# A change to a kernel

A Trainium2 kernel in raw Bass. Each change is traced through the code before it is run; then its result is given, and at the end why.

## The inputs

From the reference program:

~~~python
kernel_name = 'mk_macaron_d2_jaxref_r8_4b9b11'
~~~

The reference program's inputs, by name, type and shape:

~~~text
L0_attn_x: float32 [8, 512, 128]
L0_attn_ln1_g: float32 [128]
L0_attn_ln1_b: float32 [128]
L0_attn_ln2_g: float32 [128]
L0_attn_ln2_b: float32 [128]
L0_attn_Wq: float32 [128, 128]
L0_attn_bq: float32 [128]
L0_attn_Wk: float32 [128, 128]
L0_attn_bk: float32 [128]
L0_attn_Wv: float32 [128, 128]
L0_attn_bv: float32 [128]
L0_attn_Wi: float32 [128, 1]
L0_attn_bi: float32 [1]
L0_attn_Wf: float32 [128, 1]
L0_attn_bf: float32 [1]
L0_attn_Wo: float32 [128, 128]
L0_attn_bo: float32 [128]
L0_attn_W1: float32 [128, 384]
L0_attn_b1: float32 [384]
L0_attn_W2: float32 [384, 128]
L0_attn_b2: float32 [128]
L0_ffn_norm_w: float32 [128]
L0_ffn_w1: float32 [512, 128]
L0_ffn_w3: float32 [512, 128]
L0_ffn_w2: float32 [128, 512]
L0_ffn_gate_w: float32 [8, 128]
L0_ffn_a1: float32 [8, 16, 128]
L0_ffn_b1: float32 [8, 512, 16]
L0_ffn_a3: float32 [8, 16, 128]
L0_ffn_b3: float32 [8, 512, 16]
L0_ffn_a2: float32 [8, 16, 512]
L0_ffn_b2: float32 [8, 128, 16]
L1_attn_Wk: float32 [128, 128]
L1_attn_Wq: float32 [128, 128]
L1_attn_Wv: float32 [128, 128]
L1_attn_Wa: float32 [128, 128]
L1_attn_Wb: float32 [128, 128]
L1_ffn_centroids: float32 [8, 128]
L1_ffn_ln_g: float32 [8, 128]
L1_ffn_ln_b: float32 [8, 128]
L1_ffn_w1: float32 [8, 128, 512]
L1_ffn_b1: float32 [8, 512]
L1_ffn_w2: float32 [8, 512, 128]
L1_ffn_b2: float32 [8, 128]
~~~

## The kernel

This version passes the check below. Parts that the changes do not touch are left out, as marked.

~~~python
from contextlib import ExitStack
import numpy as np
import concourse.bass as bass
from concourse import mybir
F32 = mybir.dt.float32
F32R = mybir.dt.float32r
BF16 = mybir.dt.bfloat16
I32 = mybir.dt.int32
ALU = mybir.AluOpType
ACT = mybir.ActivationFunctionType
AX = mybir.AxisListType.X
P = 128
T = 4
S = P * T
NCH = 8
E = 8
R = 16
J = 4
# ... lines 19 to 29 stand in the diff
        self.sem, self.k = sem, per_chunk
    def __call__(self, g, n=None, ago=0):
        v = g * self.k + ((self.k if n is None else n) - ago * self.k)
        return self.sem, (max(v, 0) if isinstance(v, int) else v)
# ... lines 34 to 36 left out
        self.gs, self.stage = c + count * stage, stage
def step(s, count, unit, lanes, call, stage, body, i=None):
# ... lines 39 to 43 left out
def pipeline(eng, count, unit, lanes, call, stage, body, first=0, skip=0, early=()):
    args = (count, unit, lanes, call, stage, body)
    first = max(lanes, unit, first)
    rounds = (count - first) // unit
    for s in range(skip, first):
        step(s, *args)
    if rounds > 0:
        with eng.Fori(0, rounds) as i:
            for s in range(first, first + unit):
                step(s, *args, i)
    for s in range(first + unit * rounds, count + lanes - 1):
        for at, run in early:
            if at == s:
                run()
        step(s, *args)
def build(nc, d, out):
    with ExitStack() as ctx:
        def sb(name, shape, dt=F32):
            return ctx.enter_context(nc.sbuf_tensor(name, shape, dt))
        def sem(name, per_chunk=1):
            return Sem(ctx.enter_context(nc.semaphore(name)), per_chunk)
        def tok(ap):
            return ap.rearrange("p (t d) -> p t d", t=T)
        bank = [ctx.enter_context(nc.psum_tensor(f"bank{i}", [P, S], F32)) for i in range(8)]
        x = sb("x", [P, NCH * T, P])
        ident = sb("ident", [P, P]); ident_bf = sb("ident_bf", [P, P], BF16)
# ... lines 70 to 81 left out
        wak = sb("wak", [P, P]); gmat = sb("gmat", [P, P]); wuT = sb("wuT", [P, P])
# ... lines 83 to 90 stand in the diff
        lg = sb("lg", [P, T, E]); lg2 = sb("lg2", [P, T, E]); gt = sb("gt", [P, T, E]); pr = sb("pr", [P, T, E])
        mx = sb("mx", [P, 4, T]); dlt = sb("dlt", [P, T]); th = sb("th", [P, T]); wts = sb("wts", [P, T])
# ... lines 93 to 97 left out
        sil = [sb(f"sil{i}", [P, S]) for i in range(2)]
        act_ = [[sb(f"act{s}{i}", [P, S]) for i in range(2)] for s in range(2)]
# ... lines 100 to 103 left out
        hT, gi, gf, go = tT, sil[0], sil[1], act_[0][0]
        iv, num, den, oaT = act_[0][1], act_[1][0], act_[1][1], gab[0][1]
        denc = sb("denc", [P, 2, T])
# ... lines 107 to 136 stand in the diff
        tick = sb("tick", [P, 1]); held = sb("held", [P, 3])
        with nc.sbuf_tensor("split", [P, 29 * S], F32R) as split:
# ... lines 139 to 141 left out
            a1s, a3s = (tuple(split[:, 8 * S + (k + i) * P:8 * S + (k + i + 1) * P] for k in range(2)) for i in (0, 2))
# ... lines 143 to 149 stand in the diff
        loads = whole(
            ("wif", wif), ("wv", wv), ("wo", wo), ("wm1", wm1),
            ("bm1", bm1), ("wm2", wm2), ("wk_l1", wk_l1), ("wq_l1", wq_l1), ("wv_l1", wv_l1), ("waT", waT), ("wbT", wbT),
# ... lines 153 to 164 stand in the diff
        scale_steps, normed, transposed = sem("scale_steps", 2), sem("normed"), sem("transposed")
# ... lines 166 to 183 left out
        top1_steps, top1_done, alpha_arg, alpha_tanh, alpha_ready = (
            sem("top1_steps", 4), sem("top1_done"), sem("alpha_arg"), sem("alpha_tanh"), sem("alpha_ready"))
# ... lines 186 to 201 stand in the diff
        sc_ready, max_done, nmax_done, exp_done, pT_ready, pT_saved = (
# ... lines 203 to 206 left out
        LAST = [STEPS.index((j, 1)) + 1 for j in range(J)]
        BH1, BH3, BV, BOUT, BMISC = (0, 1), (2, 3), (4, 5), 6, 7
# ... lines 209 to 216 stand in the diff
            if stage in (-1, len(STAGES) - 1) or STAGES[stage][0] == "l1f" or STAGES[stage + 1][0] == "l1a":
                return 0
            return 2 if STAGES[stage][0] == "l0f" and STAGES[stage + 1][0] == "l0a" else 1
        def run_stage(eng, stage, bodies):
            def args(n):
                kind, call = STAGES[n]
                return NCH, UNIT[kind], LANES[kind], call, n, bodies[kind]
# ... lines 224 to 244 stand in the diff
            return ch.stage == 0 and isinstance(ch.c, int) and ch.c == 0
        def xc(ch):
# ... lines 247 to 253 stand in the diff
            xd = d["x"].rearrange("(n p) d -> p n d", p=P)
            sp.dma_start(x[:, 0:T, :], xd[:, 0:T, :]).then_inc(x0_loaded.sem, 16)
            for dst, src in ffn_loads:
                sp.dma_start(dst, src).then_inc(ffn_loaded.sem, 16)
# ... lines 258 to 312 stand in the diff
                for c in range(NCH):
                    sp.wait_ge(*x_done(c + NCH * (len(STAGES) - 1)))
                    store(c)
            sp.wait_ge(x_stored.sem, 16 * NCH)
        @block.tensor
        def _(pe):
            mm, tr = nc.tensor.matmul, nc.tensor.transpose
# ... lines 320 to 324 left out
            def mm3(dst, w, m, start, stop, **more):
                mm(dst, w[0], m[0], start=start, stop=False, **more)
                mm(dst, w[0], m[1], start=False, stop=False, **more)
                return mm(dst, w[1], m[0], start=False, stop=stop, **more)
            def products():
# ... lines 330 to 338 stand in the diff
                        return
# ... lines 340 to 478 left out
            def route(st, pre, srt):
# ... lines 480 to 487 left out
                if pre is not None:
                    pe.wait_ge(*normed(pre.gs))
                    pe.wait_ge(*xnT_saved(pre.g, ago=1))
                    transpose4(6, lambda t: yn4[pre.p][:, t, :]).then_inc(transposed.sem, 1)
                if srt is not None:
                    pe.wait_ge(*top1_done(g))
# ... lines 494 to 528 stand in the diff
                    if main is None:
# ... lines 530 to 567 left out
            for stage, (kind, call) in enumerate(STAGES):
# ... lines 569 to 571 left out
                run_stage(pe, stage, {"l0f": l0_ffn, "l0a": l0_attn, "l1f": route, "l1a": l1_attn})
                if kind == "l1f":
# ... lines 574 to 581 stand in the diff
            act.wait_ge(ffn_loaded.sem, 16 * len(ffn_loads))
            def products():
                act.wait_ge(weights_loaded.sem, 16 * len(loads))
                act.wait_ge(prod_ready.sem, 2)
# ... lines 586 to 591 stand in the diff
                    if main is None:
# ... lines 593 to 596 left out
                    af(sil[(k - 1) % 2][:, :], bank[BH1[STEPS[k - 1][0] % 2]][:, :], ACT.Silu).then_inc(silu_done.sem, 1)
# ... lines 598 to 677 left out
            def route(st, pre, srt):
# ... lines 679 to 682 left out
                if srt is not None:
                    act.wait_ge(*alpha_arg(srt.g))
                    act.wait_ge(*alpha_ready(srt.g, ago=1))
                    af(alt[:, :], ala[:, :], ACT.Tanh, scale=0.5).then_inc(alpha_tanh.sem, 1)
                if pre is not None:
                    act.wait_ge(*factors(pre.g))
                    for t in range(T):
# ... lines 690 to 708 stand in the diff
                        return
# ... lines 710 to 734 left out
                if pre is not None:
                    act.wait_ge(*v_ready(pre.g))
                    af(fl(vu[pre.p]), bank[7][:, :], ACT.Copy).then_inc(v_saved.sem, 1)
            for stage, (kind, call) in enumerate(STAGES):
                before_stage(act, stage)
                run_stage(act, stage, {"l0f": l0_ffn, "l0a": l0_attn, "l1f": route, "l1a": l1_attn})
                if kind == "l1f":
# ... lines 742 to 748 stand in the diff
            bc = lambda ap: ap.unsqueeze(2).to_broadcast([P, T, E])
            def aggregate(g, halves, tmp, meanvar, done, ready, squares):
                even, odd = (lambda n: halves[:, :, n]), (lambda n: halves[:, :, 3 + n])
                dve.wait_ge(*done(g, 1))
                v.tensor_tensor(tmp[:, 0, :], even(1), odd(1), ALU.add)
                v.tensor_tensor(tmp[:, 1, :], even(1), odd(1), ALU.subtract)
                v.tensor_tensor(tmp[:, 2, :], even(2), odd(2), ALU.add).then_inc(done.sem, 1)
# ... lines 756 to 796 left out
            def l0_ffn(st, pre, main, tail):
# ... lines 798 to 811 left out
                def top2(s):
# ... lines 813 to 815 left out
                    def link(ins, n):
                        ins.then_inc(top2_steps.sem, 1)
                        dve.wait_ge(*top2_steps(g, n))
# ... lines 819 to 878 left out
            def l0_attn(st, pre, gat, nrm, up, dn):
# ... lines 880 to 924 left out
                if dn is not None:
                    dve.wait_ge(*mback_ready(dn.g))
                    dve.wait_ge(*z_added(dn.g))
                    v.tensor_tensor(xc(dn), tok(bank[4][:, :]), xc(dn), ALU.add).then_inc(x_done.sem, 1)
                statistics(st, EPS_LN)
            def route(st, pre, srt):
                normalise(pre, 3, False, scattered[pre.p](pre.h, ago=1) if pre is not None else None)
                if pre is not None:
                    p = pre.p % 2
                    dve.wait_ge(*x_done(pre.gs, ago=2))
# ... lines 935 to 941 stand in the diff
                        ins.then_inc(top1_steps.sem, 1)
                        dve.wait_ge(*top1_steps(g, n))
# ... lines 944 to 950 left out
                    v.tensor_tensor(ala[:, :], mx[:, 0, :], inv[p][:, :], ALU.mult).then_inc(alpha_arg.sem, 1)
# ... lines 952 to 958 stand in the diff
                    dve.wait_ge(*top1_done(g))
                    v.tensor_tensor(pos[:, :, :], bank[5][:, 0:T * E].rearrange("p (t e) -> p t e", t=T),
# ... lines 961 to 972 stand in the diff
            def tables(call):
                def link(ins, n):
# ... lines 975 to 986 stand in the diff
                                     ALU.is_ge), 6)
                v.tensor_reduce(tab[:, 0, :], past[:, :, :], AX, ALU.add)
# ... lines 989 to 1013 stand in the diff
                dve.wait_ge(*fetched[ch.p](ch.h))
# ... lines 1015 to 1018 left out
                last.then_inc(arrived.sem, 1)
                dve.wait_ge(*arrived(ch.g))
# ... lines 1021 to 1056 left out
            for stage, (kind, call) in enumerate(STAGES):
                if kind == "l1f":
                    dve.wait_ge(*routing_constants(0))
                    v.tensor_copy(nxt[:, :], region[:, :]).then_inc(routing_reset.sem, 1)
                    dve.wait_ge(*routing_reset(call))
                run_stage(dve, stage, {"l0f": l0_ffn, "l0a": l0_attn, "l1f": route, "l1a": l1_attn})
# ... lines 1063 to 1072 stand in the diff
            pool.wait_ge(zeroed.sem, 1)
            pool.affine_select(out=ident[:, :], in_=ident[:, :], compare_op=ALU.not_equal, fill=1.0, base=0,
                               pattern=[[-1, P]], channel_multiplier=1).then_inc(constants.sem, 1)
            pool.memset(neghalf[:, :], -0.5).then_inc(constants.sem, 1)
            pool.wait_ge(constants.sem, 1)
            pool.tensor_copy(ident_bf[:, :], ident[:, :]).then_inc(constants.sem, 1)
# ... lines 1079 to 1129 left out
            def l0_attn(st, pre, gat, nrm, up, dn):
# ... lines 1131 to 1137 left out
                if gat is not None:
                    g = gat.g
                    pool.wait_ge(*scan_steps(g))
                    pool.wait_ge(*gates_saved(g))
# ... lines 1142 to 1170 stand in the diff
                                   pattern=[[1, P]], channel_multiplier=-1).then_inc(routing_constants.sem, 1)
# ... lines 1172 to 1188 stand in the diff
    i = {n: np.asarray(a) for n, a in inputs.items()}
# ... lines 1190 to 1218 left out
~~~

## The check

Each version is built for the chip and then run in the instruction-level simulator with its race detector on. The run must end, and the outputs must be finite and agree with the reference within bounds. A version can fail by a data race, a semaphore race, a deadlock, NaN or inf, wrong values, a read of memory that it has not written, or a refusal by the build. The simulator fills memory that was never written with NaN and refuses most reads of bytes that still belong to an earlier tile.

## Change 1, to the kernel above

~~~diff
--- before.py
+++ after.py
@@ -19,11 +19,13 @@
 JM = 3
 EPS_LN, EPS_RMS, EPS_DEN = 1e-5, 1e-6, 1e-6
 LORA, LEAK = 2.0, 0.01
-REGION = NCH * S + P
-NT = NCH * S // P + E
+QT = 2
+Q = QT * P
+REGION = NCH * S + Q
+NT = NCH * S // Q + E - 1
 EXTRA = E * REGION
-NROWS = EXTRA + E * P
-W = P + 1
+NROWS = EXTRA + E * Q
+ZROWS = 16
 STAGES = [("l0f", 0), ("l0a", 0), ("l0f", 1), ("l1f", 0), ("l1a", 0), ("l1f", 1)]
 class Sem:
     def __init__(self, sem, per_chunk=1):
@@ -83,8 +85,7 @@
         cen = sb("cen", [P, E]); lng = sb("lng", [P, E]); lnb = sb("lnb", [P, E])
         stats = sb("stats", [P, T, 6]); part = sb("part", [P, 4, T]); mv = [sb(f"mv{i}", [P, T, 2]) for i in range(2)]
         sc = [sb(f"sc{i}", [P, 4, T]) for i in range(2)]
-        yw = [sb(f"yw{i}", [P, T, W]) for i in range(4)]
-        yn4 = [w[:, :, 0:P] for w in yw]
+        yn4 = [sb(f"yw{i}", [P, T, P]) for i in range(4)]
         yn = yn4[:2]
         ys = [sb(f"ys{i}", [P, T, P]) for i in range(2)]
         tT = [sb(f"tT{i}", [P, S]) for i in range(2)]
@@ -107,30 +108,25 @@
         z, h2, h2T = sb("z", [P, T, P]), sb("h2", [P, T, P]), gab[1][0]
         mpre, mlk, msq, moT = mT[0] + mT[1][:1], wT[0] + wT[1][:1], ua + ud[:1], oT
         stats2 = sb("stats2", [P, T, 6]); mv2 = sb("mv2", [P, T, 2]); part2 = sb("part2", [P, 4, T]); sc2 = sb("sc2", [P, 2, T])
-        lower = sb("lower", [P, P]); ones = sb("ones", [P, P]); zrow = sb("zrow", [P, 2 * E, W])
-        token_i = sb("token_i", [P, NCH * T + 2 * E], I32); token = sb("token", [P, NCH * T + 2 * E])
+        lower = sb("lower", [P, P]); ones = sb("ones", [P, P]); zrow = sb("zrow", [P, ZROWS * P])
         region = sb("region", [P, E]); one8 = sb("one8", [P, E]); tile_i = sb("tile_i", [P, NT], I32)
         tile_no = sb("tile_no", [P, NT])
         xnT = tT
-        oh1 = [sb(f"oh1{i}", [P, T, E]) for i in range(2)]
+        oh1 = sb("oh1c", [P, NCH * T, E])
         inv = [sb(f"inv{i}", [P, T]) for i in range(2)]; invs = sb("invs", [P, T]); ala = sb("ala", [P, T]); alt = sb("alt", [P, T])
         alpha = sb("alpha", [P, NCH * T])
         nxt = sb("nxt", [P, E])
-        pos = sb("pos", [P, T, E]); slot = sb("slot", [P, T]); slot_i = [sb(f"slot_i{i}", [P, T], I32) for i in range(4)]
+        pos = sb("pos", [P, T, E]); slot = sb("slot", [P, NCH * T]); row_i = sb("row_i", [P, NCH * T], I32)
+        lead = sb("lead", [P, E]); shift = sb("shift", [P, E]); moved = sb("moved", [P, NCH * T, E]); move = sb("move", [P, NCH * T])
+        slot_i = sb("slot_i", [P, NCH * T], I32)
         cnt = sb("cnt", [P, E]); cnt_i = sb("cnt_i", [P, E], I32); nt_i = sb("nt_i", [P, E], I32); ntf = sb("ntf", [P, E])
         ends = sb("ends", [P, E]); jump = sb("jump", [P, E]); past = sb("past", [P, NT, E]); hop = sb("hop", [P, NT, E])
         tab = sb("tab", [P, 2, NT]); tab_e = sb("tab_e", [P, NT], I32); tab_row = sb("tab_row", [P, NT], I32)
-        pad_i = sb("pad_i", [P, E], I32)
         rf = [sb(f"rf{i}", [P, 2, T]) for i in range(2)]
-        eb2b = sb("eb2b", [P, E, P])
-        xin = [sb(f"xin{i}", [P, W]) for i in range(4)]
-        xlT = [sb(f"xlT{i}", [P, P]) for i in range(2)]
-        hb, hbT = sil, [act_[0][0], act_[0][1]]
-        ob = [sb(f"ob{i}", [P, P]) for i in range(4)]
-        ids = [sb(f"ids{i}", [P, 1], I32) for i in range(4)]
+        eb2b = sb("eb2b", [P, E, P]); eb1r = sb("eb1r", [E * J, P]); eb1T = sb("eb1T", [P, E, J])
         got = [yn4[2], yn4[3]]
-        rows_in = nc.dram_tensor("rows_in", [NROWS, W], F32, kind="Internal").ap()
-        rows_out = nc.dram_tensor("rows_out", [NCH * S + 2 * E * P, P], F32, kind="Internal").ap()
+        rows_in = nc.dram_tensor("rows_in", [NROWS, P], F32, kind="Internal").ap()
+        rows_out = nc.dram_tensor("rows_out", [NT * Q, P], F32, kind="Internal").ap()
         yT, zT, pr_, pT = tT, mT[0], [act_[0][0], act_[0][1]], [act_[1][0], act_[1][1]]
         vu = [z, h2]
         mxr = sb("mxr", [P, 2]); nmx = sb("nmx", [P, 2]); rs = sb("rs", [P, 2]); rsi = sb("rsi", [P, T])
@@ -143,7 +139,11 @@
             ts = [parts(9), parts(11)]
             uas = [[parts(13 + 8 * p + 2 * i) for i in range(2)] for p in range(2)]
             uds = [[parts(17 + 8 * p + 2 * i) for i in range(2)] for p in range(2)]
-        e1 = sb("e1", [P, E, J * P]); e2 = sb("e2", [P, E, J, P]); eb1b = sb("eb1b", [P, E, J * P])
+        xin = [sb(f"xin{i}", [P, QT, P]) for i in range(4)]
+        xlT = [sb(f"xlT{i}", [P, Q]) for i in range(2)]
+        e1 = [sb(f"e1{i}", [P, J * P]) for i in range(3)]; e2 = [sb(f"e2{i}", [P, J, P]) for i in range(3)]
+        hT_e = [sb(f"hT_e{i}", [P, J, Q]) for i in range(2)]
+        ob = [sb(f"ob{i}", [P, QT, P]) for i in range(4)]
         whole = lambda *pairs: [(t[tuple([slice(None)] * len(d[n].shape))], d[n]) for n, t in pairs]
         ffn_loads = whole(("normw", normw), ("gate", gate), ("a1", a1), ("a3", a3), ("b1", b1), ("w1", w1), ("b3", b3),
                           ("w3", w3), ("a2", a2), ("w2", w2), ("b2", b2))
@@ -153,12 +153,10 @@
             ("cen", cen), ("lng", lng), ("lnb", lnb))
         loads += [(vecs[:, 0:7], d["vecs"]), (bif[:, :], d["bif"].to_broadcast([P, 2])),
                   (eb2b[:, :, :].rearrange("p e d -> p (e d)"), d["eb2"].to_broadcast([P, E * P]))]
-        late_loads = whole(("e1", e1), ("e2", e2)) + [
-            (eb1b[:, :, :].rearrange("p e f -> p (e f)"), d["eb1"].to_broadcast([P, E * J * P]))]
-        ffn_loaded, weights_loaded, late_loaded = sem("ffn_loaded"), sem("weights_loaded"), sem("late_loaded")
+        ffn_loaded, weights_loaded, bias_loaded = sem("ffn_loaded"), sem("weights_loaded"), sem("bias_loaded")
         x0_loaded, x_loaded, x_stored = sem("x0_loaded"), sem("x_loaded"), sem("x_stored")
         zeroed, constants = sem("zeroed"), sem("constants", 4 + E)
-        routing_constants = sem("routing_constants", 6 + E)
+        routing_constants = sem("routing_constants", 4 + E)
         prod_ready, prod_saved, scaled, spread, weight_high, weight_low = (
             sem("prod_ready"), sem("prod_saved"), sem("scaled"), sem("spread"), sem("weight_high"), sem("weight_low"))
         x_done, bn_done, stats_ready = sem("x_done"), sem("bn_done", 4), sem("stats_ready")
@@ -186,16 +184,16 @@
         rank_ready, rank_read, row_steps, rows_ready = (
             sem("rank_ready"), sem("rank_read"), sem("row_steps", 3), sem("rows_ready"))
         scattered = [sem(f"scattered{i}", 16 * T) for i in range(4)]
-        fetched = [sem(f"fetched{i}", 16) for i in range(2)]
+        fetched = [sem(f"fetched{i}", 16 * T) for i in range(2)]
         arrived = sem("arrived")
-        carried_s, carried_o, ids_ready = sem("carried_s"), sem("carried_o"), sem("ids_ready")
+        rows_zeroed, gathered = sem("rows_zeroed"), sem("gathered")
         routing_reset, inv_steps = sem("routing_reset"), sem("inv_steps", 2)
-        numbered, factors = sem("numbered"), sem("factors")
-        ends_ready, tab_steps, tabs_ready = sem("ends_ready"), sem("tab_steps", 8), sem("tabs_ready")
-        extra_zeroed, padded = sem("extra_zeroed", 16), sem("padded", 16 * E)
+        factors = sem("factors")
+        tab_steps, tabs_ready, move_steps, moved_ready = sem("tab_steps", 8), sem("tabs_ready"), sem("move_steps", 4), sem("moved_ready")
         tile_in = [sem(f"tile_in{i}", 16) for i in range(4)]
-        tile_T, xlT_saved, hid_ready, hb_ready, hbT_ready, hbT_saved, o_ready, ob_ready = (
-            sem(n) for n in ("tile_T", "xlT_saved", "hid_ready", "hb_ready", "hbT_ready", "hbT_saved", "o_ready", "ob_ready"))
+        wts_in = [sem(f"wts_in{i}", 32) for i in range(3)]
+        tile_T, xlT_saved, hid_ready, relu_act, relu_dve, o_ready, ob_ready = (
+            sem("tile_T"), sem("xlT_saved"), sem("hid_ready", 2), sem("relu_act", 2), sem("relu_dve", 2), sem("o_ready"), sem("ob_ready"))
         tile_out = [sem(f"tile_out{i}", 16) for i in range(4)]
         yT_saved, zT_ready, zT_saved, v_ready, v_saved = (
             sem("yT_saved"), sem("zT_ready"), sem("zT_saved"), sem("v_ready"), sem("v_saved"))
@@ -209,8 +207,6 @@
         SPLITS = [(a1s, a1, 1.0), (a3s, a3, 1.0), (w1s, w1, 1.0), (b1s, b1, LORA), (w3s, w3, 1.0), (b3s, b3, LORA)]
         CALLS = sum(kind == "l1f" for kind, _ in STAGES)
         AFTER = {n + 1 for n, (kind, _) in enumerate(STAGES) if kind == "l1f"}
-        def expert_of(eng, tile):
-            return eng.value_load(tab_e[0:1, bass.ds(tile.c, 1)], min_val=0, max_val=E - 1)
         LANES = {"l0f": 4, "l0a": 6, "l1f": 3, "l1a": 3}
         UNIT = {"l0f": 2, "l0a": 2, "l1f": 4, "l1a": 2}
         def steps_early(stage):
@@ -224,21 +220,20 @@
             n = steps_early(stage)
             end = NCH + LANES[STAGES[stage][0]] - 1
             early = [(end - n + k, lambda k=k: step(k, *args(stage + 1))) for k in range(n)]
-            first = NCH if STAGES[stage][0] == "l1f" else 0
+            first = NCH if STAGES[stage][0] in ("l1f", "l1a") else 0
             pipeline(eng, *args(stage), first=first, skip=steps_early(stage - 1), early=early)
         def window(eng, row, first, n, most):
             return nc.values_load_multi_w_load_instructions(row[0:1, bass.ds(first, n)], engines=(eng.engine,),
                                                             min_val=0, max_val=most)[1]
-        def experts(eng, kept, n0, n3, *tiles):
-            if n0 is None or isinstance(n0.c, int):
-                return [expert_of(eng, t) if t is not None else None for t in tiles]
-            at = n0.p
-            if at == 0:
-                kept[:] = window(eng, tab_e, n3.c, 6 if n0 not in tiles else 7, E - 1)
-            return [kept[at + {n3: 0, n0: 3}.get(t, 2)] for t in tiles]
+        def tiles(call, lanes, body):
+            for t in range(NT + lanes - 1):
+                body(*[call * NT + t - n if 0 <= t - n < NT else None for n in range(lanes)])
+        def experts(eng, first, call):
+            n = min(4, NT - first)
+            return list(window(eng, tab_e, first, n, E - 1))
         def before_stage(eng, stage):
             if stage in AFTER:
-                eng.wait_ge(*ob_ready(NT * (STAGES[stage - 1][1] + 1), ago=1))
+                eng.wait_ge(*ob_ready(NT * (STAGES[stage - 1][1] + 1) - 1))
             else:
                 eng.wait_ge(*x_done(NCH * stage, ago=1))
         def first_chunk(ch):
@@ -247,7 +242,6 @@
             return x[:, bass.ds(ch.c * T, T), :]
         def fl(ap):
             return ap.rearrange("p t d -> p (t d)")
-        kept_pe, kept_act, kept_dve = [], [], []
         @block.sync
         def _(sp):
             o = out.rearrange("a s d -> (a s) d").rearrange("(n p) d -> p n d", p=P)
@@ -258,55 +252,46 @@
             sp.dma_start(x[:, T:, :], xd[:, T:, :]).then_inc(x_loaded.sem, 16)
             for dst, src in loads:
                 sp.dma_start(dst, src).then_inc(weights_loaded.sem, 16)
+            sp.dma_start(eb1r[:, :], d["eb1"].rearrange("o (n p) -> (o n) p", p=P)).then_inc(bias_loaded.sem, 16)
             sp.wait_ge(*routing_constants(0))
-            sp.dma_start(rows_in[EXTRA:, :].rearrange("(n p) d -> p n d", p=P), zrow[:, E:, :]).then_inc(extra_zeroed.sem, 16)
-            sp.wait_ge(*x_done(NCH * max(n for n, (kind, _) in enumerate(STAGES) if kind == "l0f") + NCH - 1))
-            for dst, src in late_loads:
-                sp.dma_start(dst, src).then_inc(late_loaded.sem, 16)
+            flat = rows_in.rearrange("(p n) d -> p (n d)", p=P)
+            for n in range(0, NROWS // P, ZROWS):
+                sp.dma_start(flat[:, n * P:(n + ZROWS) * P], zrow[:, :]).then_inc(rows_zeroed.sem, 16)
             for call in range(CALLS):
-                sp.wait_ge(*ends_ready(call))
-                for e, r in enumerate(window(sp, pad_i, 0, E, EXTRA - P)):
-                    sp.dma_start(rows_in[bass.ds(r, P), :], zrow[:, e, :]).then_inc(padded.sem, 16)
                 sp.wait_ge(*tabs_ready(call))
-                sp.wait_ge(*padded(call))
                 for i in range(4):
                     sp.wait_ge(*scattered[i](NCH // 4 * (call + 1), ago=1))
-                if call == 0:
-                    sp.wait_ge(*extra_zeroed(0))
-                def load(t, b, r=None):
-                    if r is None:
-                        r = sp.value_load(tab_row[0:1, bass.ds(t, 1)], min_val=0, max_val=NROWS - P)
-                    sp.dma_start(xin[b][:, :], rows_in[bass.ds(r, P), :]).then_inc(tile_in[b].sem, 16)
-                for b in range(4):
-                    load(b, b)
-                def next_load(t, b, r=None):
-                    sp.wait_ge(*tile_T(t + NT * call))
-                    sp.wait_ge(*ids_ready(t + NT * call))
-                    load(t + 4, b, r)
-                for b in range(4):
-                    next_load(b, b)
-                with sp.Fori(0, NT // 4 - 2) as i:
-                    starts = window(sp, tab_row, 4 * i + 8, 4, NROWS - P)
-                    for b in range(4):
-                        next_load(4 * i + (4 + b), b, starts[b])
-                for b in range(4):
-                    sp.wait_ge(*tile_out[b](NT // 4 * (call + 1), ago=1))
-                def fetch(c, p):
-                    sp.dma_start(got[p], rows_out[bass.ds(c * S, S), :].rearrange("(t p) d -> p t d", p=P)
-                                 ).then_inc(fetched[p].sem, 16)
+                if call:
+                    sp.wait_ge(*o_ready(NT * call - 1))
+                def load(t, r, e):
+                    g = NT * call + t
+                    b, w = g % 4, g % 3
+                    sp.wait_ge(*tile_T(g - 4))
+                    sp.dma_start(xin[b][:, :, :], rows_in[bass.ds(r, Q), :].rearrange("(q p) d -> p q d", p=P)
+                                 ).then_inc(tile_in[b].sem, 16)
+                    sp.wait_ge(*o_ready(g - 3))
+                    sp.dma_start(e1[w][:, :], d["e1"][:, bass.ds(e, 1), :].rearrange("p a f -> p (a f)")).then_inc(wts_in[w].sem, 16)
+                    sp.dma_start(e2[w][:, :, :], d["e2"][:, bass.ds(e, 1), :, :].rearrange("p a j d -> p (a j) d")
+                                 ).then_inc(wts_in[w].sem, 16)
+                def save(t):
+                    g = NT * call + t
+                    sp.wait_ge(*ob_ready(g))
+                    sp.dma_start(rows_out[t * Q:(t + 1) * Q, :].rearrange("(q p) d -> p q d", p=P), ob[g % 4][:, :, :]
+                                 ).then_inc(tile_out[g % 4].sem, 16)
+                starts = {}
+                for t in range(NT):
+                    if t % 4 == 0:
+                        n = min(4, NT - t)
+                        starts.update(zip(range(t, t + n), zip(window(sp, tab_row, t, n, NROWS - Q), window(sp, tab_e, t, n, E - 1))))
+                    load(t, *starts[t])
+                    if t >= 3:
+                        save(t - 3)
+                for t in range(NT - 3, NT):
+                    save(t)
                 def store(c):
                     sp.dma_start(o[:, bass.ds(c * T, T), :], x[:, bass.ds(c * T, T), :]).then_inc(x_stored.sem, 16)
-                final = call == CALLS - 1 and STAGES[-1][0] == "l1f"
-                for p in range(2):
-                    fetch(p, p)
-                with sp.Fori(0, NCH // 2 - 1) as i:
-                    for p in range(2):
-                        sp.wait_ge(*arrived(2 * i + (p + NCH * call)))
-                        fetch(2 * i + (p + 2), p)
-                        if final:
-                            store(2 * i + p)
-                if final:
-                    for c in range(NCH - 2, NCH):
+                if call == CALLS - 1 and STAGES[-1][0] == "l1f":
+                    for c in range(NCH):
                         sp.wait_ge(*arrived(c + NCH * call))
                         store(c)
             if STAGES[-1][0] != "l1f":
@@ -330,9 +315,11 @@
                 pe.wait_ge(weights_loaded.sem, 16 * len(loads))
                 mm(bank[0][:, 0:P], waT[:, :], wk_l1[:, :], start=True, stop=True).then_inc(prod_ready.sem, 1)
                 mm(bank[1][:, 0:P], wv_l1[:, :], wbT[:, :], start=True, stop=True).then_inc(prod_ready.sem, 1)
+                pe.wait_ge(bias_loaded.sem, 16)
+                tr(bank[3][:, 0:E * J], eb1r[:, :], ident[0:E * J, 0:E * J]).then_inc(prod_ready.sem, 1)
                 pe.wait_ge(prod_saved.sem, 1)
                 mm(bank[2][:, 0:P], wq_l1[:, :], wak[:, :], start=True, stop=True).then_inc(prod_ready.sem, 1)
-                pe.wait_ge(prod_saved.sem, 3)
+                pe.wait_ge(prod_saved.sem, 4)
             def l0_ffn(st, pre, main, tail):
                 def hidden(k):
                     if main is None:
@@ -494,35 +481,38 @@
                     pe.wait_ge(*rank_read(g, ago=1))
                     for t in range(T + 1):
                         for u in range(min(t + 1, T)):
-                            last = mm(bank[5][:, t * E:(t + 1) * E], (lower if u == t else ones)[:, :], oh1[p][:, u, :],
+                            last = mm(bank[5][:, t * E:(t + 1) * E], (lower if u == t else ones)[:, :], oh1[:, srt.c * T + u, :],
                                       start=u == 0, stop=u == min(t, T - 1))
                     last.then_inc(rank_ready.sem, 1)
-            def expert(n0, n1, n2, n3):
-                e_n1, e_n3 = experts(pe, kept_pe, n0, n3, n1, n3)
+            def expert(n0, n1, n2):
+                if n0 is not None:
+                    pe.wait_ge(*tile_in[n0 % 4](n0 // 4))
+                    pe.wait_ge(*xlT_saved(n0 - 2))
+                    for q in range(QT):
+                        last = tr(bank[6 + n0 % 2][:, q * P:(q + 1) * P], xin[n0 % 4][:, q, :], ident[:, :])
+                    last.then_inc(tile_T.sem, 1)
                 if n1 is not None:
-                    p, e = n1.p % 2, e_n1
-                    pe.wait_ge(*xlT_saved(n1.g))
-                    pe.wait_ge(*hb_ready(n1.g, ago=2))
-                    mm(bank[p][:, :], xlT[p][:, :], e1[:, bass.ds(e, 1), :].rearrange("p a f -> p (a f)"),
-                       start=True, stop=True).then_inc(hid_ready.sem, 1)
-                if n0 is not None:
-                    pe.wait_ge(*tile_in[n0.p](n0.h))
-                    pe.wait_ge(*xlT_saved(n0.g, ago=2))
-                    tr(bank[4 + n0.p % 2][:, 0:P], xin[n0.p][:, 0:P], ident[:, :]).then_inc(tile_T.sem, 1)
+                    p, w = n1 % 2, e1[n1 % 3]
+                    pe.wait_ge(*xlT_saved(n1))
+                    pe.wait_ge(*wts_in[n1 % 3](n1 // 3))
+                    for j in range(J):
+                        if j == 0:
+                            pe.wait_ge(*relu_act(n1 - 2))
+                        if j == 2:
+                            pe.wait_ge(*relu_dve(n1 - 2))
+                        last = mm(bank[2 * p + j // 2][:, (j % 2) * Q:(j % 2 + 1) * Q], w[:, j * P:(j + 1) * P], xlT[p][:, :],
+                                  start=True, stop=True)
+                        if j % 2:
+                            last.then_inc(hid_ready.sem, 1)
                 if n2 is not None:
-                    p = n2.p % 2
-                    pe.wait_ge(*hb_ready(n2.g))
-                    pe.wait_ge(*hbT_saved(n2.g, ago=2))
-                    for j in range(J):
-                        last = tr(bank[2 + p][:, j * P:(j + 1) * P], hb[p][:, j * P:(j + 1) * P], ident[:, :])
-                    last.then_inc(hbT_ready.sem, 1)
-                if n3 is not None:
-                    p, e = n3.p % 2, e_n3
-                    pe.wait_ge(*hbT_saved(n3.g))
-                    pe.wait_ge(*ob_ready(n3.g, ago=2))
-                    for j in range(J):
-                        last = mm(bank[6 + p][:, 0:P], hbT[p][:, j * P:(j + 1) * P],
-                                  e2[:, bass.ds(e, 1), j, :].rearrange("p a d -> p (a d)"), start=j == 0, stop=j == J - 1)
+                    p, w = n2 % 2, e2[n2 % 3]
+                    pe.wait_ge(*relu_act(n2))
+                    pe.wait_ge(*relu_dve(n2))
+                    pe.wait_ge(*ob_ready(n2 - 2))
+                    for q in range(QT):
+                        for j in range(J):
+                            last = mm(bank[4 + p][:, q * P:(q + 1) * P], hT_e[p][:, j, q * P:(q + 1) * P], w[:, j, :],
+                                      start=j == 0, stop=j == J - 1)
                     last.then_inc(o_ready.sem, 1)
             def l1_attn(st, pre, main):
                 def rows(n):
@@ -574,8 +564,7 @@
                     if call == 0:
                         products()
                     pe.wait_ge(*tabs_ready(call))
-                    pe.wait_ge(late_loaded.sem, 16 * len(late_loads))
-                    pipeline(pe, NT, 4, 4, call, stage, expert, first=8)
+                    tiles(call, 3, expert)
         @block.scalar
         def _(act):
             af = nc.scalar.activation
@@ -586,6 +575,8 @@
                 af(wak[:, :], bank[0][:, 0:P], ACT.Copy).then_inc(prod_saved.sem, 1)
                 af(wuT[:, :], bank[1][:, 0:P], ACT.Copy).then_inc(prod_saved.sem, 1)
                 act.wait_ge(prod_ready.sem, 3)
+                af(eb1T[:, :, :].rearrange("p e j -> p (e j)"), bank[3][:, 0:E * J], ACT.Copy).then_inc(prod_saved.sem, 1)
+                act.wait_ge(prod_ready.sem, 4)
                 af(gmat[:, :], bank[2][:, 0:P], ACT.Copy).then_inc(prod_saved.sem, 1)
             def l0_ffn(st, pre, main, tail):
                 def silu(k):
@@ -690,19 +681,23 @@
                         xt, f = xc(pre)[:, t, :], rf[pre.p % 2]
                         last = af(xt, xt, ACT.Identity, bias=f[:, 1, t:t + 1], scale=f[:, 0, t:t + 1])
                     last.then_inc(x_done.sem, 1)
-            def expert(n0, n1, n2, n3):
-                e_n0, = experts(act, kept_act, n0, n3, n0)
+            kept = {}
+            def expert(n0, n1):
                 if n0 is not None:
-                    p, e = n0.p % 2, e_n0
-                    act.wait_ge(*tile_T(n0.g))
-                    act.wait_ge(*hid_ready(n0.g, ago=2))
-                    af(xlT[p][:, :], bank[4 + p][:, 0:P], ACT.Identity, bias=lnb[:, bass.ds(e, 1)], scale=lng[:, bass.ds(e, 1)]
-                       ).then_inc(xlT_saved.sem, 1)
-                if n2 is not None:
-                    p = n2.p % 2
-                    act.wait_ge(*hbT_ready(n2.g))
-                    act.wait_ge(*o_ready(n2.g, ago=2))
-                    af(hbT[p][:, :], bank[2 + p][:, :], ACT.Relu).then_inc(hbT_saved.sem, 1)
+                    p, t = n0 % 2, n0 % NT
+                    if t % 4 == 0:
+                        kept.update(zip(range(n0, n0 + 4), experts(act, t, n0 // NT)))
+                    act.wait_ge(*tile_T(n0))
+                    act.wait_ge(*hid_ready(n0 - 2))
+                    af(xlT[p][:, :], bank[6 + p][:, 0:Q], ACT.Identity, bias=lnb[:, bass.ds(kept[n0], 1)],
+                       scale=lng[:, bass.ds(kept[n0], 1)]).then_inc(xlT_saved.sem, 1)
+                if n1 is not None:
+                    p = n1 % 2
+                    act.wait_ge(*hid_ready(n1, 1))
+                    act.wait_ge(*o_ready(n1 - 2))
+                    for j in range(2):
+                        af(hT_e[p][:, j, :], bank[2 * p][:, j * Q:(j + 1) * Q], ACT.Relu, bias=eb1T[:, bass.ds(kept[n1], 1), j]
+                           ).then_inc(relu_act.sem, 1)
             def l1_attn(st, pre, main):
                 def rows(n):
                     if main is None:
@@ -742,7 +737,8 @@
                     if call == 0:
                         products()
                     act.wait_ge(*tabs_ready(call))
-                    pipeline(act, NT, 4, 4, call, stage, expert, first=8)
+                    act.wait_ge(prod_saved.sem, 4)
+                    tiles(call, 2, expert)
         @block.vector
         def _(dve):
             v = nc.vector
@@ -935,7 +931,6 @@
                     v.tensor_scalar(rf[p][:, 0, :], sc[p][:, 1, :], 0.5, 1.0, ALU.mult, ALU.add)
                     v.scalar_tensor_tensor(rf[p][:, 1, :], mv[p][:, :, 0], -0.5, sc[p][:, 1, :], ALU.mult, ALU.mult
                                            ).then_inc(factors.sem, 1)
-                    v.tensor_copy(yw[pre.p][:, :, P:W], token[:, bass.ds(pre.c * T, T)].unsqueeze(2)).then_inc(numbered.sem, 1)
                 if srt is not None:
                     g, p = srt.g, srt.p % 2
                     def link(ins, n):
@@ -952,7 +947,7 @@
                     link(v.tensor_tensor(gt[:, :, :], lg[:, :, :], bc(mx[:, 0, :]), ALU.is_ge), 2)
                     link(v.tensor_tensor(pr[:, :, :], gt[:, :, :], pri[:, :, :], ALU.mult), 3)
                     link(v.tensor_reduce(mx[:, 1, :], pr[:, :, :], AX, ALU.max), 4)
-                    v.tensor_tensor(oh1[p][:, :, :], pr[:, :, :], bc(mx[:, 1, :]), ALU.is_equal).then_inc(top1_done.sem, 1)
+                    v.tensor_tensor(oh1[:, srt.c * T:(srt.c + 1) * T, :], pr[:, :, :], bc(mx[:, 1, :]), ALU.is_equal).then_inc(top1_done.sem, 1)
                 statistics(st, EPS_LN)
                 if srt is not None:
                     dve.wait_ge(*rank_ready(g))
@@ -961,12 +956,12 @@
                                     nxt[:, :].unsqueeze(1).to_broadcast([P, T, E]), ALU.add).then_inc(row_steps.sem, 1)
                     dve.wait_ge(*row_steps(g, 1))
                     v.tensor_tensor(nxt[:, :], bank[5][:, T * E:T * E + E], nxt[:, :], ALU.add).then_inc(rank_read.sem, 1)
-                    v.tensor_tensor(pos[:, :, :], pos[:, :, :], oh1[p][:, :, :], ALU.mult).then_inc(row_steps.sem, 1)
+                    v.tensor_tensor(pos[:, :, :], pos[:, :, :], oh1[:, srt.c * T:(srt.c + 1) * T, :], ALU.mult).then_inc(row_steps.sem, 1)
                     dve.wait_ge(*row_steps(g, 2))
-                    v.tensor_reduce(slot[:, :], pos[:, :, :], AX, ALU.add).then_inc(row_steps.sem, 1)
+                    v.tensor_reduce(slot[:, srt.c * T:(srt.c + 1) * T], pos[:, :, :], AX, ALU.add).then_inc(row_steps.sem, 1)
                     dve.wait_ge(*row_steps(g, 3))
                     dve.wait_ge(*scattered[srt.p](srt.h, ago=1))
-                    v.tensor_copy(slot_i[srt.p][:, :], slot[:, :]).then_inc(rows_ready.sem, 1)
+                    v.tensor_copy(slot_i[:, srt.c * T:(srt.c + 1) * T], slot[:, srt.c * T:(srt.c + 1) * T]).then_inc(rows_ready.sem, 1)
                     dve.wait_ge(*alpha_tanh(g))
                     v.tensor_scalar(alpha[:, bass.ds(srt.c * T, T)], alt[:, :], 0.25, 0.25, ALU.mult, ALU.add
                                     ).then_inc(alpha_ready.sem, 1)
@@ -975,12 +970,11 @@
                     ins.then_inc(tab_steps.sem, 1)
                     dve.wait_ge(*tab_steps(call, n))
                 dve.wait_ge(*alpha_ready(NCH * call + NCH - 1))
-                v.tensor_copy(pad_i[:, :], nxt[:, :]).then_inc(ends_ready.sem, 1)
                 link(v.tensor_tensor(cnt[:, :], nxt[:, :], region[:, :], ALU.subtract), 1)
-                link(v.tensor_scalar(cnt_i[:, :], cnt[:, :], float(P - 1), None, ALU.add), 2)
-                link(v.tensor_scalar(nt_i[:, :], cnt_i[:, :], P.bit_length() - 1, None, ALU.arith_shift_right), 3)
+                link(v.tensor_scalar(cnt_i[:, :], cnt[:, :], float(Q - 1), None, ALU.add), 2)
+                link(v.tensor_scalar(nt_i[:, :], cnt_i[:, :], Q.bit_length() - 1, None, ALU.arith_shift_right), 3)
                 link(v.tensor_copy(ntf[:, :], nt_i[:, :]), 4)
-                v.tensor_scalar(jump[:, :], ntf[:, :], float(-P), float(REGION), ALU.mult, ALU.add)
+                v.tensor_scalar(jump[:, :], ntf[:, :], float(-Q), float(REGION), ALU.mult, ALU.add)
                 link(v.tensor_tensor_scan(ends[:, :], one8[:, :], ntf[:, :], 0.0, ALU.mult, ALU.add), 5)
                 over_e = lambda ap, n=NT: ap.unsqueeze(1).to_broadcast([P, n, E])
                 link(v.tensor_tensor(past[:, :, :], tile_no[:, :].unsqueeze(2).to_broadcast([P, NT, E]), over_e(ends[:, :]),
@@ -989,25 +983,33 @@
                 link(v.tensor_tensor(hop[:, :, :], past[:, :, :], over_e(jump[:, :]), ALU.mult), 7)
                 link(v.tensor_reduce(tab[:, 1, :], hop[:, :, :], AX, ALU.add), 8)
                 v.tensor_scalar(tab_e[:, :], tab[:, 0, :], float(E - 1), None, ALU.min)
-                v.scalar_tensor_tensor(tab_row[:, :], tile_no[:, :], float(P), tab[:, 1, :], ALU.mult, ALU.add
+                v.scalar_tensor_tensor(tab_row[:, :], tile_no[:, :], float(Q), tab[:, 1, :], ALU.mult, ALU.add
                                        ).then_inc(tabs_ready.sem, 1)
-            def expert(n0, n1, n2, n3):
-                e_n1, e_n3 = experts(dve, kept_dve, n0, n3, n1, n3)
+                def link2(ins, n):
+                    ins.then_inc(move_steps.sem, 1)
+                    dve.wait_ge(*move_steps(call, n))
+                link2(v.tensor_tensor(lead[:, :], ends[:, :], ntf[:, :], ALU.subtract), 1)
+                link2(v.scalar_tensor_tensor(shift[:, :], lead[:, :], float(Q), region[:, :], ALU.mult, ALU.subtract), 2)
+                link2(v.tensor_tensor(moved[:, :, :], oh1[:, :, :], over_e(shift[:, :], NCH * T), ALU.mult), 3)
+                link2(v.tensor_reduce(move[:, :], moved[:, :, :], AX, ALU.add), 4)
+                v.tensor_tensor(row_i[:, :], slot[:, :], move[:, :], ALU.add).then_inc(moved_ready.sem, 1)
+            kept = {}
+            def expert(n0, n1, n2):
                 if n1 is not None:
-                    dve.wait_ge(*tile_in[n1.p](n1.h))
-                    dve.wait_ge(*tile_out[n1.p](n1.h, ago=1))
-                    v.tensor_copy(ids[n1.p][:, :], xin[n1.p][:, P:W]).then_inc(ids_ready.sem, 1)
-                    p, e = n1.p % 2, e_n1
-                    dve.wait_ge(*hid_ready(n1.g))
-                    dve.wait_ge(*hbT_ready(n1.g, ago=2))
-                    v.tensor_tensor(hb[p][:, :], bank[p][:, :], eb1b[:, bass.ds(e, 1), :].rearrange("p a f -> p (a f)"), ALU.add
-                                    ).then_inc(hb_ready.sem, 1)
-                if n3 is not None:
-                    p, e = n3.p % 2, e_n3
-                    dve.wait_ge(*o_ready(n3.g))
-                    dve.wait_ge(*tile_out[n3.p](n3.h, ago=1))
-                    v.tensor_tensor(ob[n3.p][:, :], bank[6 + p][:, 0:P], eb2b[:, bass.ds(e, 1), :].rearrange("p a d -> p (a d)"), ALU.add
-                                    ).then_inc(ob_ready.sem, 1)
+                    p, t = n1 % 2, n1 % NT
+                    if t % 4 == 0:
+                        kept.update(zip(range(n1, n1 + 4), experts(dve, t, n1 // NT)))
+                    dve.wait_ge(*hid_ready(n1))
+                    dve.wait_ge(*o_ready(n1 - 2))
+                    for j in range(2, J):
+                        v.tensor_scalar(hT_e[p][:, j, :], bank[2 * p + 1][:, (j - 2) * Q:(j - 1) * Q],
+                                        eb1T[:, bass.ds(kept[n1], 1), j], 0.0, ALU.add, ALU.max).then_inc(relu_dve.sem, 1)
+                if n2 is not None:
+                    p = n2 % 2
+                    dve.wait_ge(*o_ready(n2))
+                    dve.wait_ge(*tile_out[n2 % 4](n2 // 4 - 1))
+                    v.tensor_tensor(ob[n2 % 4][:, :, :], bank[4 + p][:, 0:Q].rearrange("p (q d) -> p q d", q=QT),
+                                    eb2b[:, bass.ds(kept[n2], 1), :].to_broadcast([P, QT, P]), ALU.add).then_inc(ob_ready.sem, 1)
             def arrive(ch):
                 if ch is None:
                     return
@@ -1063,10 +1065,10 @@
                 if kind == "l1f":
                     tables(call)
                     dve.wait_ge(*tabs_ready(call))
-                    dve.wait_ge(late_loaded.sem, 16 * len(late_loads))
-                    pipeline(dve, NT, 4, 4, call, stage, expert, first=8)
+                    dve.wait_ge(prod_saved.sem, 4)
+                    tiles(call, 3, expert)
             if STAGES[-1][0] == "l1f":
-                pipeline(dve, NCH, 2, 1, CALLS - 1, stage, arrive)
+                pipeline(dve, NCH, 2, 1, CALLS - 1, stage, arrive, first=NCH)
         @block.gpsimd
         def _(pool):
             pool.memset(ident[:, :], 0.0).then_inc(zeroed.sem, 1)
@@ -1142,29 +1144,40 @@
                     pool.wait_ge(*oab_ready(g, ago=1))
                     pool.tensor_tensor(out=oaT[:, :], in0=num[:, :], in1=go[:, :], op=ALU.mult).then_inc(oa_ready.sem, 1)
                 scales(st)
-            def carry_wait(ready, g, done, n):
-                pool.wait_ge(*done(g, ago=1))
-                pool.wait_ge(*ready(g))
-                pool.tensor_tensor(out=held[:, n:n + 1], in0=one8[:, 0:1], in1=one8[:, 0:1], op=ALU.mult).then_inc(done.sem, 1)
             def route(st, pre, srt):
                 scales(st)
                 if srt is not None:
-                    carry_wait(rows_ready, srt.g, carried_s, 1)
+                    if srt.g == 0:
+                        pool.wait_ge(rows_zeroed.sem, 16 * (NROWS // P // ZROWS))
+                    pool.wait_ge(*rows_ready(srt.g))
                     for t in range(T):
-                        pool.indirect_dma_start(rows_in[:, :], bass.IndirectOffsetOnAxis(slot_i[srt.p][:, t:t + 1], 0),
-                                                yw[srt.p][:, t, :], None).then_inc(scattered[srt.p].sem, 16)
-            def expert(n0, n1, n2, n3):
-                if n3 is not None:
-                    carry_wait(ob_ready, n3.g, carried_o, 2)
-                    pool.indirect_dma_start(rows_out[:, :], bass.IndirectOffsetOnAxis(ids[n3.p][:, 0:1], 0), ob[n3.p][:, :], None
-                                            ).then_inc(tile_out[n3.p].sem, 16)
+                        at = slot_i[:, srt.c * T + t:srt.c * T + t + 1]
+                        pool.indirect_dma_start(rows_in[:, :], bass.IndirectOffsetOnAxis(at, 0), yn4[srt.p][:, t, :], None
+                                                ).then_inc(scattered[srt.p].sem, 16)
+            def gather(c, call):
+                if c >= NCH:
+                    return
+                pool.wait_ge(*arrived(c + NCH * call - 2))
+                for t in range(T):
+                    at = row_i[:, c * T + t:c * T + t + 1]
+                    pool.indirect_dma_start(got[c % 2][:, t, :], None, rows_out[:, :], bass.IndirectOffsetOnAxis(at, 0)
+                                            ).then_inc(fetched[c % 2].sem, 16)
+            def results_stored(call):
+                pool.wait_ge(*moved_ready(call))
+                for b in range(4):
+                    n = len([g for g in range(NT * (call + 1)) if g % 4 == b])
+                    pool.wait_ge(*tile_out[b](n - 1))
             def l1_attn(st, pre, main):
+                if st is not None:
+                    if st.c == 0:
+                        gather(0, st.g // NCH)
+                    gather(st.c + 1, st.g // NCH)
                 scales(st, rows=(1,))
             def constants_for_routing():
                 for e in range(E):
                     pool.memset(region[:, e:e + 1], float(e * REGION)).then_inc(routing_constants.sem, 1)
                 pool.memset(one8[:, :], 1.0).then_inc(routing_constants.sem, 1)
-                pool.memset(zrow[:, :, 0:P], 0.0).then_inc(routing_constants.sem, 1)
+                pool.memset(zrow[:, :], 0.0).then_inc(routing_constants.sem, 1)
                 pool.memset(lower[:, :], 1.0).then_inc(zeroed.sem, 1)
                 pool.wait_ge(zeroed.sem, 2)
                 pool.affine_select(out=lower[:, :], in_=lower[:, :], compare_op=ALU.is_gt, fill=0.0, base=0,
@@ -1172,17 +1185,16 @@
                 pool.iota(tile_i[:, :], pattern=[[1, NT]], base=0, channel_multiplier=0).then_inc(zeroed.sem, 1)
                 pool.wait_ge(zeroed.sem, 3)
                 pool.tensor_copy(tile_no[:, :], tile_i[:, :]).then_inc(routing_constants.sem, 1)
-                pool.iota(token_i[:, :], pattern=[[P, NCH * T + 2 * E]], base=0, channel_multiplier=1).then_inc(zeroed.sem, 1)
-                pool.wait_ge(zeroed.sem, 4)
-                pool.tensor_copy(token[:, :], token_i[:, :]).then_inc(routing_constants.sem, 1)
-                pool.tensor_copy(zrow[:, :, P:W], token_i[:, NCH * T:].unsqueeze(2)).then_inc(routing_constants.sem, 1)
                 pool.wait_ge(*routing_constants(0))
             for stage, (kind, call) in enumerate(STAGES):
                 run_stage(pool, stage, {"l0f": l0_ffn, "l0a": l0_attn, "l1f": route, "l1a": l1_attn})
                 if stage == 0:
                     constants_for_routing()
                 if kind == "l1f":
-                    pipeline(pool, NT, 4, 4, call, stage, expert, first=8)
+                    results_stored(call)
+            if STAGES[-1][0] == "l1f":
+                for c in range(NCH):
+                    gather(c, CALLS - 1)
 def kernel(**inputs):
     import concourse.bacc as bacc
     from concourse.bass_utils import run_bass_kernel_spmd as run
~~~

### Trace

1. Hunks in order.
   - Constants: QT=2, Q=256, REGION=4352, NT=23, NROWS, ZROWS=16.
   - Buffers: yn4 without the token column, `zrow` [P,2048], oh1 [P,32,E], whole-call slot/row_i/slot_i, lead/shift/moved/move, eb1r/eb1T. `rows_out` is now [NT*Q,P].
   - After `split`: xin, xlT, e1 x3, e2 x3, hT_e, ob.
   - Semaphores: bias_loaded, rows_zeroed, moved_ready, move_steps, wts_in, relu_act, relu_dve. hid_ready has 2 per tile, fetched 16*T. `gathered` is unused.
   - Helpers: l1a unrolled, `tiles`, `experts`, `before_stage`.
   - SP: zeroing, weight streaming, saves.
   - PE: bias transpose, one-hot slices, new expert.
   - ACT, DVE: experts and the row move. Pool: scatters, gathers, constants.

2. Table sizes. The sum of ceil(c/256) over 8 experts with 4096 tokens is at most floor((4096+8*255)/256)=23, so NT=23 is enough. The smallest total is 16. Surplus tiles get row EXTRA+(t-total)*256, at most 34816+6*256=36352. NROWS=34816+2048=36864 and the bound is 36608. REGION=17*256, so a full expert's 16 tiles stay inside.

3. Zeroing. NROWS/128=288 and 288/16=18 DMAs, the last covering 272..287. Pool waits `16 * (NROWS // P // ZROWS)`=288=18*16, so it sees all of them. Partial tiles read zeros in call 0 and zeros or old finite rows in call 1. The removed pads have no reader left.

4. `routing_constants` is 4+E. Increments: E regions, one8, zrow, lower, tile_no = E+4. `zeroed` rises to 3 and its last wait is 3. The counts agree.

5. Space. `split` takes 29*2048=59392 B. Its successors: xin 4096, xlT 2048, e1 6144, e2 6144, hT_e 8192, ob 4096 = 30720 B, below split. Outside, the old xin, xlT and ob (about 5 KiB) and 17 columns of past/hop go, while oh1, moved, eb1r and small vectors add less. No growth at the peak.

6. Could the new tensors overwrite `split` while l0f still reads it? The explicit x_done wait on SP is gone. SP waits `tabs_ready(call)`, which DVE raises after alpha_ready(7) of stage 3. Entry to that stage is behind `x_done(NCH * stage, ago=1)`, which follows the last l0f products. xlT, hT_e and ob writes come after tile_T. Ordered through that chain.

7. Bias transpose. eb1r [32,128] gives bank3[:,0:32], column e*J+j, matching eb1T. prod_ready reaches 1, 2, 3 (bias), then 4 after prod_saved>=1. ACT waits 2, saves two, waits 3, saves eb1T, waits 4, saves gmat: prod_saved=4. PE, ACT and DVE wait 4 before the experts. PE waits bias_loaded 16 for eb1r. Bank 3's l0f users end before stage 3.

8. SP loads, g=0: tile_T(-4) and o_ready(-3) clamp to 0. For g=4, tile_T(0)=1 frees xin[0]. For g=3, o_ready(0)=1 frees e1[0] and e2[0]. The two weight DMAs give 32 and PE waits `wts_in[n1 % 3](n1 // 3)`, 32*(n//3+1). The slot's next pair is issued only after o_ready(g-3), so a later pair cannot fill an earlier count. For g=23 (call 1): slot 23%3=2, index 7, wait 256; g=2,5,...,23 are 8 loads. That matches.

9. Can load, save and compute close a cycle? Load t needs o(t-3), made in PE step t-1 with tiles up to t-1, all already loaded. That o needs ob(t-5), which needs tile_out of t-9, saved in SP iteration t-6. Tail: `range(NT - 3, NT)` saves 20, 21, 22. No cycle.

10. PE step s: tile_T(s) after xlT_saved(s-2); hidden s-1 after xlT_saved(s-1) and relus of s-3; output s-2 after relus of s-2 and ob(s-4). ACT step s: xlT(s) after hid(s-2), then relu(s-1). DVE step s: relu(s-1), then ob(s-2). For s=2: PE needs relu 0, made in ACT and DVE step 1 from hid 0 of PE step 1. It progresses, also for the last tile.

11. PSUM. ACT waits `hid_ready(n1, 1)`=2g+1 and reads bank 2p while PE fills 2p+1; DVE waits 2g+2 and reads 2p+1. PE returns to 2p after relu_act(n-2) and to 2p+1 after relu_dve(n-2). Outputs use 4+p, transposes 6+p. The Trainium skill's PSUM page forbids two engines in one bank and quadrant at once; these waits prevent it. Output groups q=0 and q=1 share a bank, but q=0 finishes its four j before q=1 starts, so clearing written-bits loses no partial sum.

12. Layout. Hidden is w[:, jP:].T @ xlT: features on partitions, 256 tokens, so the bias is [P,1], legal for ACT bias and for `tensor_scalar` add then max 0. Output uses lhsT hT_e[:, j, qP:] and rhs e2[:, j, :]. xin, xlT, ob and the save all take q-major rows. `ob` has one PSUM input and one broadcast SBUF input.

13. Expert values. At t=4, kept gains 4..7 while kept[3] stays for the lagging lane; at t=20 three values load. n0%NT restarts at g=23. Both readers hold the table ready wait.

14. Row move. lead=ends-ntf, shift=256*lead-region, move selects by one-hot, and row_i=slot+move=256*lead+rank, inside 23*256. Each step is separated by `move_steps` 1..4. oh1 and slot were finished behind top1_done and row_steps 3. srt.c is an integer since l1f has first=NCH and zero rounds; l1a is now likewise.

15. Are scatters safe without `carry_wait`? `pool.wait_ge(*rows_ready(srt.g))` stands directly before them on the same issuing engine. The DMA page of the Trainium skill places any semaphore wait on the issuing sequencer before dispatch, so that wait orders them. slot_i and yn4 reuse waits `scattered`. Call 1 scatters follow call 0 loads through tile_in, PE and DVE.

16. Gathers. `results_stored(0)`: tiles per slot 6,6,6,5, so waits 96,96,96,80; call 1: 46 tiles, 12,12,11,11. All outputs have landed, and moved_ready covers row_i. Gather c waits arrived(c-2) before reusing got[c%2]; four DMAs give 64=16*T. got aliases yn4[2], yn4[3]; their scatters were waited for by SP before any load. Final gathers 0..7 run against unrolled arrives and the stores wait arrived.

17. Does the gather lookahead block? At Pool step c it needs arrived(c-1), and DVE makes that from a gather issued one step earlier. Call 1, c=0: arrived(6), long met. Call 1 saves into rows_out follow DVE's fetched waits. The body calling `arrive` is partly left out; the shown waits close no loop.

18. Weighing. No fault found. The riskiest new access is the gather of rows_out by row_i; `pool.wait_ge(*tile_out[b](n - 1))` with moved_ready closes it. Streamed weights come next, closed by `o_ready(g - 3)` and wts_in. Residual risk lies in builder handling of the dynamic slices and unseen lines. The forecast is a pass.

Verdict before the run: it passes the check (chance of passing: 80 in 100).

### Result

The version passed the check.

## Why change 1 passed

A near version was refused by the build:

~~~text
AssertionError: ran out of SBUF while allocating tensor split (dt.float32r[128, 14848]); need 59392B, have 49620B (base=179724, top=229344)
  line 1213, in kernel: build(nc, d, out)
  line 137, in build: with nc.sbuf_tensor("split", [P, 29 * S], F32R) as split:
~~~

From that version to this one (the hunks that bear on the fault; 15 others are left out):

~~~diff
--- before.py
+++ after.py
@@ -113,22 +113,19 @@
         tile_no = sb("tile_no", [P, NT])
         xnT = tT
-        oh1 = [sb(f"oh1{i}", [P, T, E]) for i in range(2)]
+        oh1 = sb("oh1c", [P, NCH * T, E])
         inv = [sb(f"inv{i}", [P, T]) for i in range(2)]; invs = sb("invs", [P, T]); ala = sb("ala", [P, T]); alt = sb("alt", [P, T])
         alpha = sb("alpha", [P, NCH * T])
         nxt = sb("nxt", [P, E])
-        pos = sb("pos", [P, T, E]); slot = sb("slot", [P, T]); slot_i = sb("slot_i", [P, NCH * T], I32)
+        pos = sb("pos", [P, T, E]); slot = sb("slot", [P, NCH * T]); row_i = sb("row_i", [P, NCH * T], I32)
+        lead = sb("lead", [P, E]); shift = sb("shift", [P, E]); moved = sb("moved", [P, NCH * T, E]); move = sb("move", [P, NCH * T])
+        slot_i = sb("slot_i", [P, NCH * T], I32)
         cnt = sb("cnt", [P, E]); cnt_i = sb("cnt_i", [P, E], I32); nt_i = sb("nt_i", [P, E], I32); ntf = sb("ntf", [P, E])
         ends = sb("ends", [P, E]); jump = sb("jump", [P, E]); past = sb("past", [P, NT, E]); hop = sb("hop", [P, NT, E])
         tab = sb("tab", [P, 2, NT]); tab_e = sb("tab_e", [P, NT], I32); tab_row = sb("tab_row", [P, NT], I32)
         rf = [sb(f"rf{i}", [P, 2, T]) for i in range(2)]
-        eb2b = sb("eb2b", [P, E, P]); eb1T = sb("eb1T", [P, J, E])
-        xin = [sb(f"xin{i}", [P, QT, P]) for i in range(4)]
-        xlT = [sb(f"xlT{i}", [P, Q]) for i in range(2)]
-        e1 = [sb(f"e1{i}", [P, J * P]) for i in range(3)]; e2 = [sb(f"e2{i}", [P, J, P]) for i in range(3)]
-        hT_e = [sb(f"hT_e{i}", [P, J, Q]) for i in range(2)]
-        ob = [sb(f"ob{i}", [P, QT, P]) for i in range(4)]
+        eb2b = sb("eb2b", [P, E, P]); eb1r = sb("eb1r", [E * J, P]); eb1T = sb("eb1T", [P, E, J])
         got = [yn4[2], yn4[3]]
         rows_in = nc.dram_tensor("rows_in", [NROWS, P], F32, kind="Internal").ap()
-        rows_out = nc.dram_tensor("rows_out", [NROWS, P], F32, kind="Internal").ap()
+        rows_out = nc.dram_tensor("rows_out", [NT * Q, P], F32, kind="Internal").ap()
         yT, zT, pr_, pT = tT, mT[0], [act_[0][0], act_[0][1]], [act_[1][0], act_[1][1]]
         vu = [z, h2]
@@ -143,4 +140,9 @@
             uas = [[parts(13 + 8 * p + 2 * i) for i in range(2)] for p in range(2)]
             uds = [[parts(17 + 8 * p + 2 * i) for i in range(2)] for p in range(2)]
+        xin = [sb(f"xin{i}", [P, QT, P]) for i in range(4)]
+        xlT = [sb(f"xlT{i}", [P, Q]) for i in range(2)]
+        e1 = [sb(f"e1{i}", [P, J * P]) for i in range(3)]; e2 = [sb(f"e2{i}", [P, J, P]) for i in range(3)]
+        hT_e = [sb(f"hT_e{i}", [P, J, Q]) for i in range(2)]
+        ob = [sb(f"ob{i}", [P, QT, P]) for i in range(4)]
         whole = lambda *pairs: [(t[tuple([slice(None)] * len(d[n].shape))], d[n]) for n, t in pairs]
         ffn_loads = whole(("normw", normw), ("gate", gate), ("a1", a1), ("a3", a3), ("b1", b1), ("w1", w1), ("b3", b3),
~~~

The easiest place to break was SBUF space around `split`, `[P, 29 * S]` F32R, which takes 29 x 512 x 4 = 59392 B per partition. The near version allocated `xin`, `xlT`, `e1`, `e2`, `hT_e` and `ob` before `with nc.sbuf_tensor("split", ...)`. Its message gives base 179724 and 49620 B left, so it was 9772 B short.

This version allocates those six after the `with` block ends. They take 4096 + 2048 + 6144 + 6144 + 8192 + 4096 = 30720 B, which fits in the 59392 B that `split` gave back. The other size changes before `split` (`oh1`, `slot`, `row_i`, `lead`, `shift`, `moved`, `move`, `eb1r`) add 2736 B. The base then comes to about 179724 + 2736 - 30720 = 151740 B, before any padding, and `split` ends near 211132, below 229344. The rule is the allocator's limit, stated by the message.

Sharing the bytes needs order in time. SP passes `sp.wait_ge(*tabs_ready(call))` before it loads `xin`, `e1` or `e2`. DVE raises that only after `alpha_ready(NCH * call + NCH - 1)`, when the last `l0f` stage is over. The near run stopped at the allocation, so its other differences were not run.

The trace in hindsight. The forecast was right. Steps 5 and 6 decided it: 30720 B under the 59392 B of `split`, with the reuse ordered through `tabs_ready`. Step 5 called growth outside `split` smaller than what was removed, without a byte total; the build shows only that the whole fits.

Step 17 is false in "from a gather issued one step earlier". `gather(st.c + 1, ...)` issues gather c-1 at Pool step c-2, two steps earlier for c of 2 or more; only c=1 has one step. The conclusion stands.

Step 6 partly rests on left-out `l0f` lines and step 17 on the left-out part of `arrive`. The pass settles the builder's handling of the dynamic slices and these orders in the simulator, not on a chip.

To carry over. When a change adds working buffers to a kernel with a large scoped tensor, total the bytes live inside that scope, and for each buffer placed after it find the wait that follows the last use of the released bytes.
